# A change to a kernel

A Trainium2 kernel in raw Bass. Each change is traced through the code before it is run; then its result is given, and at the end why.

## The inputs

From the reference program:

~~~python
kernel_name = 'mk_gnn_resnorm_d1_gnn_r8_71a1ea'
~~~

The reference program's inputs, by name, type and shape:

~~~text
x: float32 [12500, 16]
src: int32 [400000]
dst: int32 [400000]
edge_attr_13: float32 [400000, 13]
L0_gnn_fnet_w1: float32 [13, 32]
L0_gnn_fnet_b1: float32 [32]
L0_gnn_fnet_w2: float32 [32, 256]
L0_gnn_fnet_b2: float32 [256]
L0_gnn_gru_w_ih: float32 [48, 16]
L0_gnn_gru_w_hh: float32 [48, 16]
L0_gnn_gru_b_ih: float32 [48]
L0_gnn_gru_b_hh: float32 [48]
~~~

## The kernel

This version passes the check below. Parts that the changes do not touch are left out, as marked.

~~~python
from contextlib import ExitStack
import concourse.bass as bass
from concourse import mybir
P = 128
BANK = 512
F32 = mybir.dt.float32
I32 = mybir.dt.int32
U32 = mybir.dt.uint32
ALU = mybir.AluOpType
ACT = mybir.ActivationFunctionType
AX_X = mybir.AxisListType.X
WIN = 10
SPAN = 144
XWIN = 64
TPB = 16
BPS = 4
TPS = TPB * BPS
HT = 8
HPB = TPB // HT
HPS = TPS // HT
# ... lines 21 to 23 left out
TQ = TPB // 2
BPR = 2
QUADS = 4
QS = 32
CNT = 32
ONES = 32
SPLIT = 4
# ... lines 31 to 38 stand in the diff
PARTS = 2
LOW_BITS = 12
AR = 25
KB = 4
I16 = mybir.dt.int16
F32R = mybir.dt.float32r
def pe_tiles(rnd, k):
    first, some = sum(BY_PE[rnd][:k]), BY_PE[rnd][k]
    return [(first + j, sum(GT[:k + 1]) - some + j, HT * (k + 1) - some + j) for j in range(some)]
def gnn_program(nc, x, x_t, src_tiles, src_pe_rows, src_pe_cols, dst_rows, dst_tiles, ef_t, w1_diag, w2_io, w2_oi,
                ih_t, hh_t, gate_b, out):
    N, C = x.shape
    NSUP = dst_rows.shape[0]
# ... lines 52 to 56 left out
    CA = C + 1
    EDGE_TILES = 3125
    NBLK = NSUP * BPS
    NR = NBLK // BPR
    TPR = TPB * BPR
    NT = NSUP * TPS
    PAIRS = NSUP // 2
    PROWS = XWIN + HA
    GROUP = TQ * WIN
    Q = N // QUADS
    KP = N // (KB * AR)
    RP = 125
    RJ = Q // RP
    ROUNDS = 2
    JW = BANK // P
    STEPS = [(RP * j, RP * min(JW, RJ - j), j, min(JW, RJ - j)) for j in range(0, RJ, JW)]
# ... lines 73 to 81 left out
    def ring(rnd, i, par):
        whole = rnd * NSUP + par
        return whole % 2, i + (whole // 2 + 1)
# ... lines 85 to 88 left out
    def landed(rnd, i, par, b, half):
        buf, _ = ring(rnd, i, par)
# ... lines 91 to 93 left out
        first = pool_tiles(rnd, 0, b, half) - usual if par == 0 else 0
        last = pool_tiles(rnd, NSUP - 1, b, half) - usual if isinstance(i, int) and i == PAIRS else 0
        return i * (16 * usual) + 16 * (earlier + usual + first + last)
    def keys_use(rnd, i, par):
        buf, use = ring(rnd, i, par)
        return use - sum(ring(r, 0, 0)[0] == buf for r in range(rnd + 1))
# ... lines 100 to 102 left out
    def pe_total(rnd):
        return (NSUP - 1) * sum(sum(BY_PE[r]) for r in range(rnd))
    def pe_count(rnd, s, n):
        return pe_total(rnd) + (s - 1) * sum(BY_PE[rnd]) + n
    def pe_slot(rnd, par, n):
        return ((par + 1) * sum(BY_PE[rnd]) + n) % 2
# ... lines 109 to 111 left out
    low_d = nc.dram_tensor("low_d", [NR, BPR], F32, kind="Internal").ap()
# ... lines 113 to 115 left out
    shift_d = nc.dram_tensor("shift_d", [TQ, NR, 2 * BPR], F32, kind="Internal").ap()
    with ExitStack() as ctx:
        def sb(name, shape, dt=F32):
            return ctx.enter_context(nc.sbuf_tensor(name, shape, dt))
        def ps(name, shape):
            return ctx.enter_context(nc.psum_tensor(name, shape, F32))
        def sem(name):
            return ctx.enter_context(nc.semaphore(name))
# ... lines 124 to 128 left out
        bias = sb("bias", [P, 6])
        bias_rz = sb("bias_rz", [P, 2])
        spread_of = sb("spread_of", [P, QUADS])
        ident = sb("ident", [P, P])
        iota = sb("iota", [P, SPAN])
        lane = sb("lane", [GROUP, 1])
# ... lines 135 to 152 stand in the diff
        xg = sb("xg", [P, 2, TPS, CA])
        rel = sb("rel", [P, NT])
        fan = sb("fan", [P, 2, HT, CA, WIN])
        shared = sb("shared", [P, max(CA * BPS * TQ * WIN, 8 * GW + QUADS * RJ * C)])
        pev = shared[:, 0:CA * BPS * TQ * WIN].rearrange("p (i t n) -> p i t n", i=CA, n=WIN)
# ... lines 158 to 160 left out
        place = sb("place", [GROUP, 2 * BPS, SPAN])
        acc_all = sb("acc_all", [P, N + SPAN])
        acc = acc_all[0:CNT + C, :]
# ... lines 164 to 166 left out
        rel_x = sb("rel_x", [P, 1])
        h_xt = sb("h_xt", [HA, P])
        prod_x = sb("prod_x", [P, C, C])
        msg_x = sb("msg_x", [P, CNT + C])
        hot_x = sb("hot_x", [P, XWIN])
# ... lines 172 to 182 stand in the diff
        deg = counts[0:ONES + 1, 0:GW]
        share = counts[0:ONES + 1, GW:GW + NS * P].rearrange("k (c p) -> k c p", c=NS)
        spare = shared[:]
# ... lines 186 to 198 stand in the diff
                              for m in range(4))
        rows = spare[0:RP, 8 * GW:8 * GW + QUADS * RJ * C].rearrange(
            "p (q j c) -> p q j c", q=QUADS, j=RJ)
        cent = fan[:].rearrange("p k a b c -> p (k a b c)")[0:RP, 0:QUADS * RJ * C].rearrange(
            "p (q j c) -> p q j c", q=QUADS, j=RJ)
        ps_all = ps("ps_all", [P, 8 * BANK])
        ps_p = [ps_all[:, b * BANK:(b + 1) * BANK] for b in (0, 1)]
        ps_h = ps_all[:, 2 * BANK:3 * BANK]
        ps_g = [ps_all[:, b * BANK:b * BANK + AR * C] for b in (3, 6)]
        ps_agg = ps_all[:, 4 * BANK:5 * BANK]
        ps_x = ps_all[:, 4 * BANK:5 * BANK]
# ... lines 210 to 216 stand in the diff
        def ps_window(b, bank=5):
            return ps_all[:, bank * BANK + (b % 2) * SPAN:bank * BANK + (b % 2 + 1) * SPAN]
        s_net = sem("s_net")
        s_gru = sem("s_gru")
        s_dst = sem("s_dst")
# ... lines 222 to 230 left out
        s_iota = sem("s_iota")
        s_ident = sem("s_ident")
        s_tab = sem("s_tab")
# ... lines 234 to 239 left out
        s_xg = [[[sem(f"s_xg{k}_{b}_{f}") for f in range(HPB)] for b in range(BPS)] for k in range(2)]
        s_src = sem("s_src")
        s_key = sem("s_key")
        s_key_d = sem("s_key_d")
        s_keys = [sem(f"s_keys{k}") for k in range(2)]
# ... lines 245 to 250 stand in the diff
        s_xg_pe = sem("s_xg_pe")
        s_h = sem("s_h")
        s_relu = sem("s_relu")
        s_h_out = [sem(f"s_h_out{k}") for k in range(2)]
        s_h_in = [sem(f"s_h_in{k}") for k in range(2)]
# ... lines 256 to 301 left out
        def node_rows(table, c):
            off, w, _, jn = STEPS[c]
            return table.rearrange("(q n) c -> q n c", q=QUADS)[:, off:off + w, :].rearrange(
                "q (p j) c -> p q (j c)", j=jn)
        def step_rows(t, c):
            _, _, j, jn = STEPS[c]
# ... lines 308 to 314 left out
        def for_supers(eng, emit, many=1):
            first = 1 + (PAIRS - 1) % many
# ... lines 317 to 324 left out
        def is_first(i, par):
            return isinstance(i, int) and i == 0 and par == 0
        def is_last(i):
            return isinstance(i, int) and i == PAIRS
# ... lines 329 to 335 left out
        def wait_pos(eng, s, value):
            if not (isinstance(value, int) and value <= 0):
                eng.wait_ge(s, value)
        @block.sync
        def _(sp):
            for rnd in range(ROUNDS):
                def emit(i, par, rnd=rnd):
                    sup = 2 * i + par
                    done = rnd * NSUP + sup - 1
                    buf, _ = ring(rnd, i, par)
                    wait_pos(sp, s_super, done)
                    sp.dma_start(idx[:, buf, :], src_tiles[bass.ds(sup * P, P), :]).then_inc(s_idx[buf], 16)
                    if is_first(i, par) and rnd == 0:
                        sp.wait_ge(s_dst_nat, 16)
                    if rnd == 0:
                        wait_pos(sp, s_h, done * HPS)
                        sp.dma_start(ef[:, buf], ef_t[bass.ds(sup, 1)].rearrange("a r k e -> r (a k) e")).then_inc(
                            s_ef[buf], 16)
                    if is_first(i, par) and rnd == 0:
                        sp.dma_start(src_row.bitcast(I32), src_pe_rows).then_inc(s_src, 16)
                        sp.dma_start(src_col.bitcast(I32), src_pe_cols).then_inc(s_src, 16)
                        sp.dma_start(nodes_f[0],
                                     x.rearrange("(p n) c -> p (n c)", p=KP)).then_inc(s_node, 16)
                        sp.wait_ge(s_key, 1)
                        sp.dma_start(key_d, key_out).then_inc(s_key_d, 16)
                        sp.wait_ge(s_key_d, 16)
                    if not is_last(i):
                        sp.dma_start(keys[:, 1 - buf, :],
                                     key_d[bass.ds(sup + 1, 1), :].to_broadcast([P, TG * P])).then_inc(
                                         s_keys[1 - buf], 16)
                    if rnd == 0 and not is_first(i, par):
                        sp.wait_ge(s_relu, sup * HPS)
                        sp.dma_start(h_d[bass.ds(sup - 1, 1)].rearrange("a p w -> p (a w)"),
                                     h_sb[:, 1 - buf].rearrange("p t k -> p (t k)")).then_inc(s_h_out[1 - buf], 16)
                    if rnd > 0:
                        if is_first(i, par):
                            sp.wait_ge(s_h_out[0], 16 * (PAIRS + 1))
                            sp.wait_ge(s_h_out[1], 16 * PAIRS)
                        sp.wait_ge(s_p, done * QPS)
                        if isinstance(i, int) and i == 0 and par == 1:
                            sp.wait_ge(s_parts, rnd + 1)
                        sp.dma_start(h_sb[:, buf].rearrange("p t k -> p (t k)"),
                                     h_d[bass.ds(sup, 1)].rearrange("a p w -> p (a w)")).then_inc(s_h_in[buf], 16)
                    if is_first(i, par) and rnd > 0:
                        sp.wait_ge(s_g, pe_total(rnd))
                        sp.wait_ge(s_table, 16 * NS * rnd)
                        sp.dma_start(nodes_f[1],
                                     table2.rearrange("(p n) c -> p (n c)", p=KP)).then_inc(s_node, 16)
                for_supers(sp, emit)
                if rnd == 0:
                    for q in range(QUADS):
                        lo = QS * q + C
                        sp.dma_start(mh[lo:lo + C, 0:Q], x_t[:, q * Q:(q + 1) * Q]).then_inc(s_mh, 16)
                    sp.wait_ge(s_relu, NSUP * HPS)
                    last_buf, _ = ring(0, PAIRS, 0)
                    sp.dma_start(h_d[NSUP - 1], h_sb[:, last_buf].rearrange("p t k -> p (t k)")).then_inc(s_h_out[last_buf], 16)
                    sp.wait_ge(s_end, 1)
                    sp.dma_start(deg_d.unsqueeze(0), acc[CNT:CNT + 1, 0:N]).then_inc(s_deg_d, 16)
                    sp.wait_ge(s_deg_d, 16)
                    for q in range(QUADS):
                        whole = (NS - 1) * GW
                        sp.dma_start(deg[q * 8:q * 8 + NS - 1, :],
                                     deg_d[q * Q:q * Q + whole].rearrange("(c w) -> c w", w=GW)).then_inc(s_deg, 16)
                        sp.dma_start(deg[q * 8 + NS - 1:q * 8 + NS, 0:Q - whole],
                                     deg_d[q * Q + whole:(q + 1) * Q].unsqueeze(0)).then_inc(s_deg, 16)
            sp.wait_ge(s_super, ROUNDS * NSUP - 1)
            sp.wait_ge(s_p, (ROUNDS * NSUP - 1) * QPS)
            for c in range(NS):
                sp.dma_start(step_rows(xrows, c), node_rows(x, c)).then_inc(s_xrows, 16)
            sp.wait_ge(s_y, 1)
            for c in range(SPLIT):
                sp.dma_start(node_rows(out, c), step_rows(rows, c)).then_inc(s_out, 16)
            sp.wait_ge(s_out, 16 * NS)
            sp.wait_ge(s_table, 16 * NS * (ROUNDS - 1))
        @block.gpsimd
        def _(pool):
            pool.iota(lane[0:WIN, :], [[1, 1]], base=0, channel_multiplier=1,
# ... lines 413 to 419 stand in the diff
            pool.affine_select(out=ident[:], in_=ident[:], compare_op=ALU.not_equal, fill=1.0, base=0,
                               pattern=[[-1, P]], channel_multiplier=1).then_inc(s_ident, 1)
            for rnd in range(ROUNDS):
                rows_of = x if rnd == 0 else table2
                if rnd > 0:
                    pool.wait_ge(s_table, 16 * NS * rnd)
                def emit(i, par, rnd=rnd, rows_of=rows_of):
                    sup = 2 * i + par
                    buf, use = ring(rnd, i, par)
                    pool.wait_ge(s_idx[buf], 16 * use)
                    wait_pos(pool, s_super, rnd * NSUP + sup - 1)
                    for b in range(BPS):
                        for half in range(HPB):
                            behind = 2 * (b * HPB + half - LEAD + 1)
                            if not (rnd == 0 and isinstance(i, int) and i == 0):
                                wait_pos(pool, s_p, (rnd * NSUP + sup) * QPS + behind)
                                pool.nop(nofuse=True)
                            for at in pool_places(rnd, sup, b, half):
# ... lines 438 to 449 left out
                if rnd == ROUNDS - 1:
                    pool.wait_ge(s_rstd, 1)
                    pool.tensor_tensor(rows[:, :, SPLIT * JW:], cent[:, :, SPLIT * JW:],
                                       stat[:, 0, :, SPLIT * JW:].unsqueeze(3).to_broadcast(
                                           [RP, QUADS, RJ - SPLIT * JW, C]), ALU.mult).then_inc(s_y_pool, 1)
                if rnd < ROUNDS - 1:
# ... lines 456 to 459 left out
                    pool.memset(acc[:, N:N + SPAN], 0.0).then_inc(s_zero, 1)
        @block.scalar
        def _(act):
            act.wait_ge(s_idx[0], 16)
            act.dma_start(dst_nat[0:NR, :], dst_rows.rearrange("s (b e) -> (s b) e", e=TPR * P)).then_inc(s_dst_nat, 16)
            act.wait_ge(s_fill, FILLED_NET)
            act.dma_start(w1_sb[:], w1_diag).then_inc(s_net, 16)
            for j in range(2):
                act.dma_start(w2s[j * XWIN:j * XWIN + HA, :, j * C:(j + 1) * C], w2_io).then_inc(s_net, 16)
            act.dma_start(w2_sb[:], w2_oi).then_inc(s_net, 16)
            act.wait_ge(s_iota, 1)
            for t in range(1, TQ):
                act.dma_start(lane[t * WIN:(t + 1) * WIN, :], lane[0:WIN, :]).then_inc(s_lane, 16)
            act.wait_ge(s_dst_nat, 16)
            act.dma_start(dst_sb, dst_tiles).then_inc(s_dst, 16)
            act.wait_ge(s_base, 1)
            act.dma_start(base_d, base[:]).then_inc(s_base_d, 16)
            act.dma_start(low_d, low_less[:]).then_inc(s_base_d, 16)
# ... lines 478 to 484 stand in the diff
            act.dma_start(meta_d.rearrange("k (r b) -> r k b", b=BPR), meta_w[:]).then_inc(s_meta_w, 16)
            act.wait_ge(s_meta_w, 32)
            act.dma_start(meta[0:1, 0:2 * NBLK], meta_d.rearrange("k n -> (k n)").unsqueeze(0)).then_inc(s_meta, 16)
            for t in range(TQ):
                act.dma_start(slot_of[t * WIN:(t + 1) * WIN, :],
                              shift_d[t].rearrange("r g -> (r g)").unsqueeze(0)
                              .to_broadcast([WIN, NSUP * 2 * BPS])).then_inc(s_slot, 16)
            act.wait_ge(s_fill, FILLED_GRU)
            for q in range(QUADS):
# ... lines 494 to 497 left out
                act.dma_start(bias[h_of, :], gate_b).then_inc(s_gru, 16)
            def relu(sup, buf, k):
                act.wait_ge(s_h, sup * HPS + k + 1)
                act.activation(h_sb[:, buf, k * HT:(k + 1) * HT, :].rearrange("p t k -> p (t k)"),
                               ps_h[:, 0:HT * HA], ACT.Relu).then_inc(s_relu, 1)
            def keep_products(rnd, quad, b, k, times=1):
                ci = CA if rnd == 0 else C
                act.wait_ge(s_p, quad + 1)
                bank = ps_p[k % 2][0:PROWS, 0:2 * CA * WIN].rearrange(
                    "p (u i n) -> p u i n", u=2, i=CA)[:, :, 0:ci, :]
                at = b * TQ + 2 * k
                act.copy(pev[0:PROWS, 0:ci, at:at + 2, :].rearrange("p i u n -> p u i n"),
# ... lines 510 to 513 left out
                act.copy(agg_sb[:, 0:kinds, :].rearrange("p k g -> p (k g)"),
                         ps_agg[:, 0:kinds * GROUP]).then_inc(s_agg_sb, 1)
            def keep_turned(rnd, sup):
                kinds = 2 if rnd == 0 else 1
                act.wait_ge(s_turn, sup + 1)
# ... lines 519 to 524 stand in the diff
                    last = act.copy(mh[QS * q:QS * q + C, off:off + w],
                                    acc[0:C, q * Q + off:q * Q + off + w])
                last.then_inc(s_pack, 1)
            def to_rows(rnd, c):
                k = rnd * NS + c + 1
# ... lines 530 to 534 left out
                act.wait_ge(s_rows, rnd * NS + c + 1)
                act.activation(step_rows(rows, c), step_rows(cent, c), ACT.Square).then_inc(s_sq, 1)
            for k in range(HPS):
                relu(0, 0, k)
            act.wait_ge(s_iota, 2)
# ... lines 540 to 550 stand in the diff
                            if not is_empty(i, par, b * HPB + half):
                                after = halves_done(i, par, b * HPB + half) - 1
                                for k in range(half * QPB // HPB, (half + 1) * QPB // HPB):
                                    ends = (k + 1) % (QPB // HPB) == 0
                                    keep_products(rnd, sup * QPS + b * QPB + k, b, k,
                                                  times=1 + ends * after * (QPB // HPB))
                            if b == 1 and half == 1 and not is_first(i, par):
                                keep_turned(rnd, sup - 1)
                            if rnd == 0 and not is_last(i):
# ... lines 560 to 565 stand in the diff
                act.wait_ge(s_gru, 16 * GRU_LOADS)
                act.activation(warm[:], bias[:, 0:1], ACT.Sigmoid)
                act.wait_ge(s_end, rnd + 1)
                pack(rnd, 0)
                pack(rnd, 1)
                for c, (off, w, _, _) in enumerate(STEPS):
# ... lines 572 to 575 left out
                    act.activation(r_q[:, c % 2, 0:w], ps_all[:, R_BANK:R_BANK + w], ACT.Sigmoid,
                                   bias=bias_rz[:, 0:1])
                    act.activation(z_q[:, c % 2, 0:w], ps_all[:, Z_BANK:Z_BANK + w], ACT.Sigmoid,
                                   bias=bias_rz[:, 1:2]).then_inc(s_rz, 1)
# ... lines 580 to 582 left out
                    act.activation(n_q[:, c % 2, 0:w], t_q[:, c % 2, 0:w], ACT.Tanh,
                                   bias=bias[:, 2:3]).then_inc(s_n, 1)
# ... lines 585 to 590 left out
            act.activation(stat[:, 1], stat[:, 0], ACT.Sqrt, bias=eps[0:RP, :],
                           scale=1.0 / C).then_inc(s_sd, 1)
# ... lines 593 to 596 left out
        def _(pe):
            pe.wait_ge(s_net, 16 * NET_LOADS)
            def hidden(rnd, i, par, sup, k):
                buf, use = ring(rnd, i, par)
                if k == 0:
                    pe.wait_ge(s_ef[buf], 16 * use)
                wait_pos(pe, s_relu, sup * HPS + k)
                pe.matmul(ps_h[:, 0:HT * HA], ef[:, buf, k, :], w1_sb[:],
                          start=True, stop=True).then_inc(s_h, 1)
            def gather_rows(rnd, par, s, k):
                for j, (n, _, _) in enumerate(pe_tiles(rnd, k)):
                    count, slot = pe_count(rnd, s, n), pe_slot(rnd, par, n)
                    pe.wait_ge(s_src_hot, count + 1)
# ... lines 610 to 616 stand in the diff
                cols = (CA if rnd == 0 else C) * WIN
                pe.wait_ge(s_fan, sup * HPS + b * HPB + half + 1)
                for k in range(half * QPB // HPB, (half + 1) * QPB // HPB):
                    quad = sup * QPS + b * QPB + k
                    wait_pos(pe, s_pev, quad - 1)
                    for u in range(2):
                        for j in range(2):
                            t = 2 * j + u
                            last = pe.matmul(
                                ps_p[k % 2][j * XWIN:j * XWIN + HA, u * CA * WIN:u * CA * WIN + cols],
# ... lines 627 to 629 left out
                    ends = (k + 1) % (QPB // HPB) == 0
                    last.then_inc(s_p, 1 + ends * after * (QPB // HPB))
            def aggregate(rnd, sup):
                pe.wait_ge(s_pev, (sup + 1) * QPS)
                pe.wait_ge(s_super, sup + 1)
                for i in range(C):
                    for b in range(BPS):
                        last = pe.matmul(ps_agg[b * 2 * C:(b + 1) * 2 * C, 0:GROUP], w2s[0:PROWS, i, :],
                                         pev[0:PROWS, i, b * TQ:(b + 1) * TQ, :].rearrange("p t n -> p (t n)"),
                                         start=(i == 0), stop=(i == C - 1))
                if rnd == 0:
                    for b in range(BPS):
                        last = pe.matmul(ps_agg[b * 2 * C:(b + 1) * 2 * C, GROUP:2 * GROUP], pick[0:PROWS, :],
                                         pev[0:PROWS, C, b * TQ:(b + 1) * TQ, :].rearrange("p t n -> p (t n)"),
                                         start=True, stop=True)
                last.then_inc(s_agg, 1)
            def turn(rnd, sup):
                pe.wait_ge(s_agg_sb, sup + 1)
                for kind in range(2 if rnd == 0 else 1):
                    lo = 2 * GROUP + kind * P
                    last = pe.matmul(ps_agg[0:GROUP, lo:lo + P], agg_sb[:, kind, :], ident[:],
                                     start=True, stop=True)
                last.then_inc(s_turn, 1)
            def scatter(rnd, sup, pair, bank=5):
# ... lines 654 to 658 left out
                for b in (2 * pair, 2 * pair + 1):
                    for j in range(2):
                        last = pe.matmul(ps_window(b, bank)[0:rows_out, :], agg_t[:, 2 * b + j, 0:rows_out],
                                         place[:, 2 * b + j, :], start=(j == 0), stop=(j == 1))
                last.then_inc(s_sc, 1)
# ... lines 664 to 672 left out
            for rnd in range(ROUNDS):
                if rnd > 0:
                    pe.wait_ge(s_rows, NS * rnd)
                def emit(i, par, rnd=rnd):
                    s = 2 * i + par
                    sup = rnd * NSUP + s
                    buf, _ = ring(rnd, i, par)
                    if rnd == 0:
                        pe.wait_ge(s_relu, (sup + 1) * HPS)
# ... lines 682 to 725 left out
                pe.wait_ge(s_picked, pe_total(rnd + 1))
                scatter(rnd, rnd * NSUP + NSUP - 1, 1, bank=6)
                pe.wait_ge(s_gru, 16 * GRU_LOADS)
                pe.wait_ge(s_relu, NSUP * HPS)
                pe.wait_ge(s_agg_t, (rnd + 1) * NSUP)
                def transposes(c):
                    off, w, _, jn = STEPS[c]
# ... lines 733 to 735 left out
                    for j in range(jn):
                        col = TR_BANK0 + (c % 2) * BANK + j * P
                        nodes = mh[:, off:off + w].rearrange("c (p j) -> c j p", j=jn)[:, j, :]
                        last = pe.matmul(ps_all[0:RP, col:col + P], nodes,
                                         (ident if rnd < ROUNDS - 1 else center)[:], start=True, stop=True)
                    last.then_inc(s_tr, 1)
# ... lines 742 to 769 left out
        def _(dve):
            links = [0]
            def link(ins):
                links[0] += 1
                ins.then_inc(s_link, 1)
                dve.wait_ge(s_link, links[0])
# ... lines 776 to 783 left out
            for j in range(2):
                dve.memset(pick[j * XWIN + HID:j * XWIN + HA, j * C:(j + 1) * C], 1.0)
# ... lines 786 to 788 left out
            dve.memset(xg[:, :, :, C:CA], 1.0)
            dve.memset(agg_t[:], 0.0)
            dve.wait_ge(s_dst_nat, 16)
            by_tile = dst_nat[0:NR, :].rearrange("s (t e) -> s t e", t=TPR)
            dve.tensor_reduce(lo_hi[:, 0, :], by_tile, AX_X, ALU.min).then_inc(s_tab, 1)
            dve.tensor_reduce(lo_hi[:, 1, :], by_tile, AX_X, ALU.max).then_inc(s_tab, 1)
            dve.wait_ge(s_tab, 2)
            def by_block(t):
                return t.rearrange("s (b t) -> s b t", b=BPR)
            dve.tensor_reduce(low[:], by_block(lo_hi[:, 0, :]), AX_X, ALU.min).then_inc(s_tab, 1)
            dve.wait_ge(s_tab, 3)
# ... lines 800 to 808 stand in the diff
            link(dve.scalar_tensor_tensor(out=base[:], in0=shift[:], scalar=float(SPAN - WIN) + 0.5, in1=base[:],
                                          op0=ALU.is_ge, op1=ALU.mult))
            link(dve.tensor_tensor(base[:], lo_hi[:, 0, :], base[:], ALU.subtract))
            dve.drain().then_inc(s_base, 1)
            for j in range(2):
# ... lines 814 to 831 stand in the diff
            def key_of(key, src, whole):
                link(dve.tensor_scalar(whole.bitcast(I32), src.bitcast(I32), 0.5, 1.0 / AR, ALU.add, ALU.mult))
                link(dve.tensor_scalar(key, whole.bitcast(I32), float(AR), None, ALU.mult))
                link(dve.tensor_tensor(whole, src.bitcast(I32), key, ALU.subtract))
                link(dve.tensor_scalar(whole, whole, 0.0, float(AR), ALU.is_lt, ALU.mult))
                link(dve.tensor_tensor(key, key, whole, ALU.subtract))
            def split_nodes(rnd):
                dve.wait_ge(s_node, 16 * (rnd + 1))
                for lo in range(0, KB * AR * C, BANK):
                    w = min(BANK, KB * AR * C - lo)
                    whole, upper = nodes_f[rnd][:, lo:lo + w], upper_f[rnd][:, 0:w]
                    link(dve.tensor_scalar(upper.bitcast(U32), whole.bitcast(U32), LOW_BITS, LOW_BITS,
                                           ALU.logical_shift_right, ALU.logical_shift_left))
                    dve.tensor_copy(nodes_part[0][:, lo:lo + w], upper)
                    link(dve.tensor_tensor(nodes_part[1][:, lo:lo + w], whole, upper, ALU.subtract))
                dve.drain().then_inc(s_parts, 1)
            key_of(key_row, src_row, whole_row)
# ... lines 849 to 854 left out
            def relative(lo, hi):
# ... lines 856 to 859 left out
                at, more = cut(rel), prod_x[:].rearrange("p a b -> p (a b)")[:, 0:(hi - lo) * TPB]
                dve.tensor_tensor(at, cut(dst_sb), cut(base_b), ALU.subtract)
                link(dve.tensor_tensor(in_tiles(more), in_tiles(cut(base_b)),
                                       low_b[:, lo:hi].unsqueeze(2).to_broadcast([P, hi - lo, TPB]), ALU.subtract))
                link(dve.scalar_tensor_tensor(out=more, in0=at, scalar=float(WIN) - 0.5, in1=more,
                                              op0=ALU.is_ge, op1=ALU.mult))
                link(dve.tensor_tensor(at, at, more, ALU.add))
            relative(0, AHEAD)
            dve.wait_ge(s_meta, 16)
            dve.tensor_reduce(meta[0:1, 2 * NBLK:2 * NBLK + NSUP],
                              meta[0:1, NBLK:2 * NBLK].rearrange("a (s b) -> a s b", b=BPS), AX_X,
                              ALU.max).then_inc(s_more, 1)
            dve.wait_ge(s_more, 1)
            dve.wait_ge(s_slot, 16 * TQ)
# ... lines 874 to 881 stand in the diff
            sums_x = dve.alloc_register("sums_x")
            dve.reg_mov(sums_x, 0)
            start_x = dve.alloc_register("start_x")
            near = iota_ps[:, 0:WIN].unsqueeze(1).to_broadcast([P, HT, WIN])
            def one_hot(s, b, half, times=1):
                col = s * TPS + (b * TPB + half * HT)
                dve.tensor_tensor(hot[:, half], near,
                                  rel[:, bass.ds(col, HT)].unsqueeze(2).to_broadcast([P, HT, WIN]),
                                  ALU.is_equal).then_inc(s_hot, times)
            def spread(rnd, i, par, sup, b, half):
                buf, _ = ring(rnd, i, par)
                at = b * TPB + half * HT
                ci = CA if rnd == 0 else C
                dve.wait_ge(s_hot, sup * HPS + b * HPB + half + 1)
                wait_pos(dve, s_p, sup * QPS + (b * HPB + half - 1) * (QPB // HPB))
                dve.wait_ge(s_xg[buf][b][half], landed(rnd, i, par, b, half))
                if not is_first(i, par):
                    dve.wait_ge(s_xg_pe, pe_count(rnd, 2 * i + par, sum(BY_PE[rnd][:b * HPB + half + 1])))
                dve.tensor_tensor(fan[:, half, :, 0:ci, :],
                                  xg[:, buf, at:at + HT, 0:ci].unsqueeze(3).to_broadcast([P, HT, ci, WIN]),
                                  hot[:, half].unsqueeze(2).to_broadcast([P, HT, ci, WIN]),
                                  ALU.mult).then_inc(s_fan, halves_done(i, par, b * HPB + half))
            def rows_hot(rnd, s):
                wait_pos(dve, s_picked, pe_count(rnd, s, 0))
# ... lines 906 to 938 stand in the diff
                                  slot_of[:, bass.ds(s * 2 * BPS, 2 * BPS)].unsqueeze(2).to_broadcast(
                                      [GROUP, 2 * BPS, SPAN]),
                                  ALU.is_equal).then_inc(s_place, 1)
            def add_windows(rnd, s, sup, pair):
                rows_out = CNT + C if rnd == 0 else C
                for b in (2 * pair, 2 * pair + 1):
# ... lines 945 to 948 left out
                    window = acc[0:rows_out, bass.ds(start, SPAN)]
                    dve.tensor_tensor(window, window, ps_window(b)[0:rows_out, :], ALU.add).then_inc(s_add, 1)
            for rnd in range(ROUNDS):
# ... lines 952 to 954 left out
                def emit(i, par, rnd=rnd):
                    s = 2 * i + par
                    sup = rnd * NSUP + s
                    buf, _ = ring(rnd, i, par)
                    for b in range(BPS):
                        for half in range(HPB):
                            k = b * HPB + half
                            if not is_empty(i, par, k):
                                spread(rnd, i, par, sup, b, half)
                            if k + 1 < HPS:
                                if not is_empty(i, par, k + 1):
                                    one_hot(s, (k + 1) // HPB, (k + 1) % HPB, halves_done(i, par, k + 1))
                            elif not is_last(i):
# ... lines 968 to 989 stand in the diff
                                    relative(lo, min(NBLK, lo + CHUNK))
                            if not is_first(i, par):
                                if b == 1 and half == 0:
                                    places(s - 1, sup - 1)
# ... lines 994 to 1000 stand in the diff
                                          min_val=0, max_val=N // XWIN + 1)
                    with dve.If(more > 0):
                        if rnd == 0:
                            dve.wait_ge(s_relu, (sup + 1) * HPS)
# ... lines 1005 to 1008 left out
                        with dve.Fori(0, BPS) as b:
                            n_x = dve.value_load(meta[0:1, bass.ds(s * BPS + b + NBLK, 1)],
                                                 min_val=0, max_val=N // XWIN + 1)
                            with dve.If(n_x > 0):
                                start = dve.value_load(meta[0:1, bass.ds(s * BPS + b, 1)],
                                                       min_val=0, max_val=N)
                                with dve.Fori(0, TPB) as t:
# ... lines 1016 to 1018 left out
                                    dve.tensor_copy(x_x[:], xg[:, buf, bass.ds(b * TPB + t, 1), 0:C].rearrange(
# ... lines 1020 to 1049 left out
                if rnd == 0:
                    dve.wait_ge(s_h, NSUP * HPS)
# ... lines 1052 to 1058 left out
                last = rnd * NSUP + NSUP - 1
# ... lines 1060 to 1063 left out
                for b in range(BPS):
                    if b % 2 == 0:
                        dve.wait_ge(s_sc, 2 * last + b // 2 + 1)
                    wait_pos(dve, s_add, last * BPS + b)
                    window = acc[0:rows_out, bass.ds(starts[b], SPAN)]
                    dve.tensor_tensor(window, window, ps_window(b, 5 if b < 2 else 6)[0:rows_out, :],
                                      ALU.add).then_inc(s_add, 1)
                dve.drain().then_inc(s_end, 1)
                def mean(c):
                    off, w, _, _ = STEPS[c]
# ... lines 1074 to 1078 left out
                def before_n(c):
# ... lines 1080 to 1085 left out
                    dve.tensor_tensor(t, t, ps_all[:, IN_BANK:IN_BANK + w], ALU.add).then_inc(s_pre, 1)
                def new_h(c):
                    off, w, _, _ = STEPS[c]
# ... lines 1089 to 1092 left out
                    dve.tensor_tensor(h, n, t, ALU.add).then_inc(s_new, 1)
                def residual(c):
                    dve.wait_ge(s_tr, rnd * NS + c + 1)
                    dve.tensor_tensor(step_rows(cent, c), step_bank(c), step_rows(xrows, c), ALU.add).then_inc(s_rows, 1)
                def deviation(c):
                    _, _, j, jn = STEPS[c]
                    dve.wait_ge(s_sq, c + 1)
                    dve.tensor_reduce(stat[:, 0, :, j:j + jn], step_rows(rows, c), AX_X, ALU.add).then_inc(s_var, 1)
                if rnd == 0:
                    dve.wait_ge(s_gru, 16 * GRU_LOADS)
                    dve.wait_ge(s_mh, 16 * QUADS)
# ... lines 1104 to 1116 left out
                    dve.wait_ge(s_deg, 16 * 2 * QUADS)
# ... lines 1118 to 1137 left out
            dve.reciprocal(stat[:, 0], stat[:, 1]).then_inc(s_rstd, 1)
# ... lines 1139 to 1142 left out
def kernel(x, src, dst, edge_attr_13, L0_gnn_fnet_w1, L0_gnn_fnet_b1, L0_gnn_fnet_w2, L0_gnn_fnet_b2,
# ... lines 1144 to 1149 left out
    N, C = x.shape
# ... lines 1151 to 1154 left out
    NSUP = -(-E // SE)
# ... lines 1156 to 1193 left out
~~~

## The check

Each version is built for the chip and then run in the instruction-level simulator with its race detector on. The run must end, and the outputs must be finite and agree with the reference within bounds. A version can fail by a data race, a semaphore race, a deadlock, NaN or inf, wrong values, a read of memory that it has not written, or a refusal by the build. The simulator fills memory that was never written with NaN and refuses most reads of bytes that still belong to an earlier tile.

## Change 1, to the kernel above

~~~diff
--- before.py
+++ after.py
@@ -31,8 +31,9 @@
 AHEAD = 2 * BPS
 CHUNK = 12
 LN_EPS = 1e-5
-BY_PE = ((2, 3, 2, 2, 3, 2, 3, 2), (3, 3, 2, 2, 3, 2, 3, 2))
+BY_PE = ((3, 3, 2, 3, 3, 2, 3, 2), (3, 3, 3, 3, 3, 2, 3, 2))
 LEAD = 3
+LATE, EARLY = 0, 2
 PE_PAIRS = 7
 GT = [max(r[k] for r in BY_PE) for k in range(HPS)]
 TG = sum(GT)
@@ -135,18 +136,13 @@
         eps = sb("eps", [P, 1])
         center = sb("center", [P, P])
         warm = sb("warm", [P, 1])
-        lo_hi = sb("lo_hi", [NR, 2, TPR])
         low = sb("low", [NR, BPR])
         low_less = sb("low_less", [NR, BPR])
         base = sb("base", [NR, TPR])
         shift = sb("shift", [NR, TPR])
-        over = sb("over", [NR, TPR])
-        far = sb("far", [NR, TPR])
-        far_i = sb("far_i", [NR, TPR], I32)
         perm = sb("perm", [NR, TQ, 2 * BPR])
         meta_w = sb("meta_w", [NR, 2, BPR], I32)
         meta = sb("meta", [1, 2 * NBLK + NSUP], I32)
-        low_b = sb("low_b", [P, NBLK])
         idx = sb("idx", [P, 2, TPS], I32)
         ef = sb("ef", [EFR, 2, HPS, P])
         h_sb = sb("h_sb", [P, 2, TPS, HA])
@@ -172,11 +168,18 @@
         keys = sb("keys", [P, 2, TG * P], I16)
         at_pe = sb("at_pe", [P, NSUP * TG])
         parts = sb("parts", [P, PARTS, KB, AR * C], F32R)
-        src_hot = sb("src_hot", [P, 2, max(GT), KB, P], F32R)
+        src_hot = sb("src_hot", [P, 2, KB, max(GT) * P], F32R)
+        neg_key = sb("neg_key", [P, KB])
         at_hot = sb("at_hot", [P, TG, AR])
-        picked = sb("picked", [P, 2, C, AR])
-        stat = sb("stat", [RP, 2, QUADS, RJ])
+        picked = sb("picked", [P, 3, C, AR])
+        stat_all = sb("stat_all", [P, 2, QUADS, RJ])
         dst_nat = acc_all[:, 0:TPR * P].bitcast(I32)
+        rest = acc_all[0:NR, (2 * TPR + 32) * P:(2 * TPR + 32) * P + 5 * TPR]
+        lo_hi = rest[:, 0:2 * TPR].rearrange("s (k t) -> s k t", k=2)
+        over, far = (rest[:, m * TPR:(m + 1) * TPR] for m in (2, 3))
+        far_i = rest[:, 4 * TPR:5 * TPR].bitcast(I32)
+        stat = stat_all[0:RP]
+        low_b = stat_all[:].rearrange("p k q j -> p (k q j)")[:, 0:NBLK]
         base_b = mh[:]
         dst_sb = rel[:].bitcast(I32)
         counts = ef[:].rearrange("r a k e -> r (a k e)")
@@ -186,13 +189,13 @@
         h_flat = h_sb[:, 0].rearrange("p t k -> p (t k)")
         xrows = h_flat[0:RP, 0:QUADS * RJ * C].rearrange(
             "p (q j c) -> p q j c", q=QUADS, j=RJ)
-        src_row, whole_row = (spare[0:NSUP, m * TG * P:(m + 1) * TG * P] for m in range(2))
+        src_row, whole_row = spare[0:NSUP, 0:TG * P], acc_all[0:NSUP, 0:TG * P]
         stages = (acc_all[0:KP, TPR * P:], h_flat[0:KP, :])
         nodes_f = [t[:, 0:KB * AR * C] for t in stages]
         upper_f = [t[:, KB * AR * C:KB * AR * C + BANK] for t in stages]
         nodes_part = [parts[0:KP, m].rearrange("p k w -> p (k w)") for m in range(PARTS)]
         key_row, src_col, key_col = (acc_all[0:p, (TPR + m) * P:(TPR + m) * P + w] for p, m, w in
-                                     ((NSUP, 20, TG * P), (P, 42, NSUP * TG), (P, 52, NSUP * TG)))
+                                     ((NSUP, 20, TG * P), (P, 44, NSUP * TG), (P, 54, NSUP * TG)))
         whole_col = at_pe[:]
         key_out = src_row.bitcast(I16)[:, 0:TG * P]
         r_q, z_q, t_q, n_q = (spare[:, m * 2 * GW:(m + 1) * 2 * GW].rearrange("p (k w) -> p k w", k=2)
@@ -210,7 +213,6 @@
         iota_ps = ps_all[:, 7 * BANK:7 * BANK + SPAN]
         hot = ps_all[:, 7 * BANK + SPAN:7 * BANK + SPAN + 2 * HT * WIN].rearrange(
             "p (k t n) -> p k t n", k=2, n=WIN)
-        iota_key = ps_all[:, 7 * BANK + 480:7 * BANK + 480 + KB]
         R_BANK, Z_BANK, IN_BANK, HN_BANK, TR_BANK0 = (BANK * b for b in range(5))
         ps_inv = ps_all[:, 6 * BANK:7 * BANK]
         I_N, R, Z, H_N = range(4)
@@ -245,6 +247,7 @@
         s_node = sem("s_node")
         s_parts = sem("s_parts")
         s_at_hot = sem("s_at_hot")
+        s_src_far = sem("s_src_far")
         s_src_hot = sem("s_src_hot")
         s_g = sem("s_g")
         s_picked = sem("s_picked")
@@ -413,7 +416,7 @@
                       allow_small_or_imprecise_dtypes=True).then_inc(s_iota, 1)
             pool.iota(iota[:], [[1, SPAN]], base=0, channel_multiplier=0,
                       allow_small_or_imprecise_dtypes=True).then_inc(s_iota, 1)
-            pool.iota(picked[:, 0, 0, 0:KB], [[AR, KB]], base=0, channel_multiplier=AR * KB,
+            pool.iota(neg_key[:], [[-AR, KB]], base=0, channel_multiplier=-AR * KB,
                       allow_small_or_imprecise_dtypes=True).then_inc(s_iota, 1)
             pool.memset(ident[:], 0.0)
             pool.drain()
@@ -478,7 +481,7 @@
             act.wait_ge(s_base_d, 32)
             act.dma_start(base_b, base_d.rearrange("r t -> (r t)").unsqueeze(0)
                           .to_broadcast([P, NT])).then_inc(s_base_b, 16)
-            act.dma_start(low_b[:], low_d.rearrange("r t -> (r t)").unsqueeze(0)
+            act.dma_start(low_b, low_d.rearrange("r t -> (r t)").unsqueeze(0)
                           .to_broadcast([P, NBLK])).then_inc(s_base_b, 16)
             act.wait_ge(s_tab, 11)
             act.dma_start(shift_d.rearrange("t r g -> r t g"), perm[:]).then_inc(s_meta_w, 16)
@@ -519,6 +522,21 @@
                 act.copy(agg_t[:].rearrange("p g (a k c) -> p g a k c", a=3, k=1)[:, :, 0:2 * kinds - 1:2, 0, :],
                          ps_agg[0:GROUP, 2 * GROUP:2 * GROUP + kinds * P].rearrange(
                              "p (k g c) -> p g k c", k=kinds, c=C)).then_inc(s_agg_t, 1)
+            def src_hots(rnd, i, par, s, k):
+                buf, use = ring(rnd, i, par)
+                first, some = sum(GT[:k + 1]) - BY_PE[rnd][k], BY_PE[rnd][k]
+                if k == 0:
+                    act.wait_ge(s_keys[buf], 16 * keys_use(rnd, i, par))
+                if k > 1:
+                    act.wait_ge(s_g, pe_count(rnd, s, sum(BY_PE[rnd][:k - 1])))
+                else:
+                    wait_pos(act, s_g, pe_count(rnd, s, 0) - (1 - k) * (0 if isinstance(s, int) and s == 1 else BY_PE[rnd][HPS - 1]))
+                for kb in range(KB):
+                    act.activation(src_hot[:, k % 2, kb, 0:some * P], keys[:, buf, first * P:(first + some) * P],
+                                   ACT.Abs, bias=neg_key[:, kb:kb + 1]).then_inc(s_src_far, 1)
+                act.wait_ge(s_src_far, KB * (HPS * (rnd * (NSUP - 1) + s - 1) + k + 1))
+                hot_of = src_hot[:, k % 2, :, 0:some * P]
+                act.activation(hot_of, hot_of.bitcast(F32), ACT.Relu, bias=1.0, scale=-1.0).then_inc(s_src_hot, some)
             def pack(rnd, c):
                 off, w, _, _ = STEPS[c]
                 for q in range(QUADS - 1):
@@ -540,11 +558,14 @@
             act.wait_ge(s_parts, 1)
             act.copy(acc_all[0:CNT + C, :], iota[0:CNT + C, 0:1].to_broadcast([CNT + C, N + SPAN])).then_inc(s_acc, 1)
             act.wait_ge(s_key_d, 16)
+            act.wait_ge(s_iota, 3)
             for rnd in range(ROUNDS):
                 def emit(i, par, rnd=rnd):
                     sup = rnd * NSUP + 2 * i + par
                     buf, _ = ring(rnd, i, par)
                     for b in range(BPS):
+                        if b == 0 and not is_last(i):
+                            src_hots(rnd, i + par, 1 - par, 2 * i + par + 1, 0)
                         if b == 0 and not is_first(i, par):
                             keep_agg(rnd, sup - 1)
                         for half in range(HPB):
@@ -560,6 +581,8 @@
                                 if b == 0 and half == 0:
                                     wait_pos(act, s_h_out[1 - buf], 16 * (i + par))
                                 relu(sup + 1, 1 - buf, b * HPB + half)
+                            if not is_last(i) and b * HPB + half + 1 < HPS:
+                                src_hots(rnd, i + par, 1 - par, 2 * i + par + 1, b * HPB + half + 1)
                 for_supers(act, emit)
                 keep_agg(rnd, rnd * NSUP + NSUP - 1)
                 keep_turned(rnd, rnd * NSUP + NSUP - 1)
@@ -610,7 +633,7 @@
                     wait_pos(pe, s_picked, count - 1)
                     for kb in range(KB):
                         for m in range(PARTS):
-                            last = pe.matmul(ps_g[slot], src_hot[0:KP, k % 2, j, kb, :], parts[0:KP, m, kb, :],
+                            last = pe.matmul(ps_g[slot], src_hot[0:KP, k % 2, kb, j * P:(j + 1) * P], parts[0:KP, m, kb, :],
                                              start=(kb == 0 and m == 0), stop=(kb == KB - 1 and m == PARTS - 1))
                     last.then_inc(s_g, 1)
             def products(rnd, sup, buf, b, half, after):
@@ -800,9 +823,9 @@
             low_t = low[:].unsqueeze(2).to_broadcast([NR, BPR, TPB])
             dve.tensor_tensor(by_block(shift[:]), by_block(lo_hi[:, 0, :]), low_t,
                               ALU.subtract).then_inc(s_tab, 1)
-            dve.tensor_tensor(by_block(far[:]), by_block(lo_hi[:, 1, :]), low_t,
+            dve.tensor_tensor(by_block(far), by_block(lo_hi[:, 1, :]), low_t,
                               ALU.subtract).then_inc(s_tab, 1)
-            dve.tensor_tensor(over[:], lo_hi[:, 1, :], lo_hi[:, 0, :], ALU.subtract).then_inc(s_tab, 1)
+            dve.tensor_tensor(over, lo_hi[:, 1, :], lo_hi[:, 0, :], ALU.subtract).then_inc(s_tab, 1)
             dve.wait_ge(s_tab, 6)
             dve.tensor_scalar(low_less[:], low[:], -float(XWIN), None, ALU.add)
             link(dve.tensor_scalar(base[:], shift[:], float(XWIN), None, ALU.add))
@@ -814,18 +837,18 @@
                 dve.tensor_copy(
                     perm[:].rearrange("s (k u) (b j) -> s b k u j", u=2, j=2)[:, :, :, :, j],
                     shift[:].rearrange("s (b k j u) -> s b k j u", b=BPR, j=2, u=2)[:, :, :, j, :])
-            link(dve.tensor_scalar(over[:], over[:], float(WIN) - 0.5, None, ALU.is_ge))
-            link(dve.scalar_tensor_tensor(out=over[:], in0=shift[:], scalar=float(SPAN - WIN) + 0.5, in1=over[:],
+            link(dve.tensor_scalar(over, over, float(WIN) - 0.5, None, ALU.is_ge))
+            link(dve.scalar_tensor_tensor(out=over, in0=shift[:], scalar=float(SPAN - WIN) + 0.5, in1=over,
                                           op0=ALU.is_ge, op1=ALU.max))
-            link(dve.scalar_tensor_tensor(out=far[:], in0=far[:], scalar=float(XWIN), in1=over[:],
+            link(dve.scalar_tensor_tensor(out=far, in0=far, scalar=float(XWIN), in1=over,
                                           op0=ALU.add, op1=ALU.mult))
-            dve.tensor_copy(far_i[:], far[:]).then_inc(s_tab, 1)
+            dve.tensor_copy(far_i, far).then_inc(s_tab, 1)
             dve.tensor_copy(meta_w[:, 0, :], low[:]).then_inc(s_tab, 1)
             dve.wait_ge(s_tab, 8)
-            dve.tensor_scalar(far_i[:], far_i[:], XWIN.bit_length() - 1, None,
+            dve.tensor_scalar(far_i, far_i, XWIN.bit_length() - 1, None,
                               ALU.logical_shift_right).then_inc(s_tab, 1)
             dve.wait_ge(s_tab, 9)
-            dve.tensor_reduce(meta_w[:, 1, :], by_block(far_i[:]), AX_X, ALU.max).then_inc(s_tab, 1)
+            dve.tensor_reduce(meta_w[:, 1, :], by_block(far_i), AX_X, ALU.max).then_inc(s_tab, 1)
             dve.wait_ge(s_tab, 10)
             dve.drain().then_inc(s_tab, 1)
             dve.wait_ge(s_src, 32)
@@ -874,8 +897,7 @@
             dve.wait_ge(s_lane, 16 * (TQ - 1))
             link(dve.tensor_scalar(slot_of[:], slot_of[:], lane[:, 0:1], None, ALU.add))
             dve.drain()
-            dve.wait_ge(s_iota, 3)
-            dve.tensor_copy(iota_key, picked[:, 0, 0, 0:KB])
+            dve.wait_ge(s_iota, 2)
             link(dve.tensor_copy(iota_ps, iota[:]))
             tiles_x = dve.alloc_register("tiles_x")
             dve.reg_mov(tiles_x, 0)
@@ -906,33 +928,25 @@
                 dve.tensor_tensor(at_hot[:], iota_ps[:, 0:AR].unsqueeze(1).to_broadcast([P, TG, AR]),
                                   at_pe[:, bass.ds(s * TG, TG)].unsqueeze(2).to_broadcast([P, TG, AR]),
                                   ALU.is_equal).then_inc(s_at_hot, 1)
-            def src_hots(rnd, i, par, s, k):
-                buf, use = ring(rnd, i, par)
-                if k == 0:
-                    dve.wait_ge(s_keys[buf], 16 * keys_use(rnd, i, par))
-                for j, (_, u, _) in enumerate(pe_tiles(rnd, k)):
-                    dve.tensor_tensor(src_hot[:, k % 2, j],
-                                      keys[:, buf, u * P:(u + 1) * P].unsqueeze(1).to_broadcast([P, KB, P]),
-                                      iota_key.unsqueeze(2).to_broadcast([P, KB, P]),
-                                      ALU.is_equal).then_inc(s_src_hot, 1)
             def early(rnd, k):
                 return pe_tiles(rnd, k)[:-2]
             def late(rnd, k):
                 return pe_tiles(rnd, k)[-2:]
-            def pick_rows(rnd, par, s, tiles):
-                for n, u, _ in tiles:
+            def pick_rows(rnd, par, s, tiles, place):
+                for j, (n, u, _) in enumerate(tiles):
                     if n == 0:
                         dve.wait_ge(s_at_hot, rnd * (NSUP - 1) + s)
-                    slot = pe_slot(rnd, par, n)
                     dve.wait_ge(s_g, pe_count(rnd, s, n) + 1)
-                    wait_pos(dve, s_xg_pe, pe_count(rnd, s, n) - 1)
-                    dve.tensor_tensor(picked[:, slot], ps_g[slot].rearrange("p (a c) -> p c a", a=AR),
+                    wait_pos(dve, s_xg_pe, pe_count(rnd, s, n - j))
+                    dve.tensor_tensor(picked[:, place + j], ps_g[pe_slot(rnd, par, n)].rearrange("p (a c) -> p c a", a=AR),
                                       at_hot[:, u].unsqueeze(1).to_broadcast([P, C, AR]),
                                       ALU.mult).then_inc(s_picked, 1)
-            def keep_rows(rnd, par, s, buf, tiles):
-                for n, _, at in tiles:
-                    dve.wait_ge(s_picked, pe_count(rnd, s, n) + 1)
-                    dve.tensor_reduce(xg[:, buf, at, 0:C], picked[:, pe_slot(rnd, par, n)], AX_X, ALU.add).then_inc(s_xg_pe, 1)
+            def keep_rows(rnd, par, s, buf, tiles, place):
+                if tiles:
+                    (n, _, at), many = tiles[0], len(tiles)
+                    dve.wait_ge(s_picked, pe_count(rnd, s, n) + many)
+                    dve.tensor_reduce(xg[:, buf, at:at + many, 0:C], picked[:, place:place + many], AX_X,
+                                      ALU.add).then_inc(s_xg_pe, many)
             def places(s, sup):
                 wait_pos(dve, s_sc, 2 * sup)
                 dve.tensor_tensor(place[:], iota_ps[0:GROUP].unsqueeze(1).to_broadcast([GROUP, 2 * BPS, SPAN]),
@@ -968,22 +982,21 @@
                                 one_hot(s + 1, 0, 0)
                             if k > 0:
                                 if not is_last(i):
-                                    keep_rows(rnd, 1 - par, s + 1, 1 - buf, early(rnd, k - 1))
-                                    pick_rows(rnd, 1 - par, s + 1, late(rnd, k - 1))
+                                    keep_rows(rnd, 1 - par, s + 1, 1 - buf, early(rnd, k - 1), EARLY)
+                                    pick_rows(rnd, 1 - par, s + 1, late(rnd, k - 1), LATE)
                             elif not is_first(i, par):
-                                keep_rows(rnd, par, s, buf, early(rnd, HPS - 1))
-                                pick_rows(rnd, par, s, late(rnd, HPS - 1))
+                                keep_rows(rnd, par, s, buf, early(rnd, HPS - 1), EARLY)
+                                pick_rows(rnd, par, s, late(rnd, HPS - 1), LATE)
                             if not is_last(i):
                                 if k == 0:
                                     rows_hot(rnd, s + 1)
                                 if is_first(i, par) and k == 0 and rnd > 0:
                                     split_nodes(rnd)
-                                src_hots(rnd, i + par, 1 - par, s + 1, k)
                             if k > 0:
                                 if not is_last(i):
-                                    keep_rows(rnd, 1 - par, s + 1, 1 - buf, late(rnd, k - 1))
+                                    keep_rows(rnd, 1 - par, s + 1, 1 - buf, late(rnd, k - 1), LATE)
                             elif not is_first(i, par):
-                                keep_rows(rnd, par, s, buf, late(rnd, HPS - 1))
+                                keep_rows(rnd, par, s, buf, late(rnd, HPS - 1), LATE)
                             if rnd == 0 and isinstance(i, int) and i == 0:
                                 lo = AHEAD + (par * HPS + k) * CHUNK
                                 if lo < NBLK:
@@ -994,7 +1007,7 @@
                                 if b == 3:
                                     add_windows(rnd, s - 1, sup - 1, half)
                             if not is_last(i):
-                                pick_rows(rnd, 1 - par, s + 1, early(rnd, k))
+                                pick_rows(rnd, 1 - par, s + 1, early(rnd, k), EARLY)
                     if is_first(i, par) and rnd == 0:
                         dve.wait_ge(s_acc, 1)
                     more = dve.value_load(meta[0:1, bass.ds(s + 2 * NBLK, 1)],
~~~

### Trace

1. Hunks in order.
 - BY_PE grows; LATE, EARLY = 0, 2 are new.
 - lo_hi, over, far, far_i and low_b lose their own tensors. They become views of acc_all (`rest`) and stat_all.
 - src_hot becomes [P, 2, KB, 3*P]; neg_key is new; picked gets three places; stat is a slice of stat_all.
 - whole_row moves into acc_all; src_col and key_col move to 44 and 54.
 - iota_key (PSUM bank 7) goes; s_src_far is new.
 - Pool's third iota fills neg_key.
 - src_hots moves from VectorE to ScalarE (Abs, then Relu), with waits on s_keys, s_g and s_src_far.
 - gather_rows indexes the new src_hot layout.
 - VectorE set-up drops `[:]` on the views and waits s_iota 2.
 - pick_rows and keep_rows work in places; keep_rows reduces several tiles at once.

2. Constants. Row sums are 21 and 22, and GT = (3,3,3,3,3,2,3,2), so TG = 22. EDGE_TILES = 3125 and TPS = 64 give 49 supers. NSUP-1 = 48 is even, so pe_slot still equals the parity of pe_count.

3. Does the acc_all layout overlap itself? TPR = 32.
 - key_row is 6656..9472, src_col 9728..10806 (49*22 = 1078), key_col 11008..12086, rest 12288..12448.
 - whole_row is 0..2816, over dst_nat. The printed reductions of dst_nat precede key_of on the same queue.
 - The end, 12448, needs N+144 columns. The old key_col end, 84*128+980 = 11732, with KP <= 128 and N a multiple of 500, leaves N as 12000 or 12500. N is 12500 by the printed shape of x; 12500 fits and 12000 would not. 400000 edges over 12500 nodes is an even 32, so the bounds likely hold.

4. Are the one-hots right? neg_key[p, kb] = -(25*kb + 100*p). Keys are multiples of 25, so Abs gives 0 or at least 25, and Relu(1-x) gives exactly 1 or 0. Coarser F32R rounding cannot turn 25 into anything below 1. The Trainium skill's ScalarE page gives func(scale*in+bias), with Abs and Relu as filler in every set. ScalarE waits s_iota 3 before the loop, so neg_key is written before it is read. The values close.

5. Count s_src_far. Each call adds KB = 4. For rnd 0, s 1, k 0 the wait is 4; for k 7 it is 32; for s 2, k 0 it is 36; the last, rnd 1, s 48, k 7, is 4*8*96 = 3072. Each equals all increments so far, so Relu reads finished Abs data.

6. Is src_hot[k%2] free when rewritten? For k = 2 the wait is pe_count(s, 3): group 0 done. For k = 1 it is every gather of s-1. For k = 0 it is that less 2, so group 6 done. At s = 1 of round 1 it is pe_total(1) = 48*21 = 1008. Reuse is ordered.

7. Places in picked. A group of three has early [tile 0] at place 2 and late [1, 2] at places 0, 1. A group of two has no early tile. The pick waits s_xg_pe >= pe_count(n-j), so the preceding list is reduced first. The reduce waits s_picked up to its last tile. Program order is keep early(k-1), pick late(k-1), keep late(k-1), pick early(k), so nothing waits on a later instruction of its own queue. PE tile n needs tile n-2 picked; tile 2 of a group needs the early pick at the same step. No cycle appears among the printed lines.

8. What ordering went with the removed VectorE src_hots? In round 1 the old queue ran `split_nodes(rnd)` and then `src_hots(rnd, i + par, ...)`, whose increments of s_src_hot released PE. Thus s_src_hot also said that `nodes_part`, views of parts, had been rewritten.

9. Follow round 1, super 0, k = 0 now. gather_rows prints two waits before its matmul: `pe.wait_ge(s_src_hot, count + 1)` with count = 1008, and `wait_pos(pe, s_picked, count - 1)`, 1007. The second was met in round 0. The first comes from ScalarE, after s_keys and s_g >= 1008. SP loads those keys in emit(0,0) before it starts the `nodes_f[1]` DMA. So src_hot can be ready before table2 has even arrived.

10. Does another route order PE after the split? `pe.wait_ge(s_rows, NS * rnd)` is met by round 0's `to_rows` steps, before the split. The products of k = 0 wait on s_fan, which comes from `spread`; in VectorE order that stands before split_nodes. s_parts reaches 2 after the split; its printed waiters are ScalarE (value 1, before the loop) and SP at par = 1 (value 2). PE has none in the printed lines. VectorE's later `pick_rows` waits for s_g, which is the opposite direction.

11. Result for parts: VectorE writes `parts[0:KP, m]` in round 1 while PE's matmul reads `parts[0:KP, m, kb, :]` for s = 1, with no edge either way. In round 0 ScalarE's `act.wait_ge(s_parts, 1)` stands before the loop, so that round is ordered. Lines 682 to 725 of PE's emit are left out; the old code needed no wait there.

12. keys also changed reader. SP in emit(2,·) waits s_super for super 0 and then overwrites the keys that held super 1. ScalarE reads them at k = 7 during super 0. On VectorE, step 7 picks only late(6), and early(7) is empty because BY_PE ends in 2, so VectorE can finish super 0 without any proof of the k = 7 Abs. SP's other waits (s_h >= 8, s_relu >= 8) concern earlier work. The DMA write against that ScalarE read is also unordered as printed; the s_super increment itself lies in left-out lines.

13. The other moved buffers: low_b in stat_all is read by relative during round 0, while stat is first written in the last round. src_hot's F32R readers are unchanged in shape, [KP, P]. Net SBUF growth is about 2 KB per partition, a small amount.

14. Weighing: the one-hot values, the counts and the places hold. Two orderings that VectorE's queue supplied were lost when src_hots moved: keys against the reload, met early in round 0, and parts against round 1's split. The engines run independently, so a race detector should report unordered accesses before any comparison. Stale parts would otherwise yield wrong values. A data race is the forecast, with doubt only from left-out waits.

Verdict before the run: it fails with a data race (chance of passing: 14 in 100).

### Result

The version failed with a data race.

~~~text
RaceCondition: Single-core race (core 0)
WRITE(keys) without proper synchronization with prior op READ(keys) which is Activation instruction #109, but this WRITE is only synchronized with Activation instructions through #102. The current op is SDMA packets on HWDGE queue of SP (qSPDynamicHW) engines 0,1,2,3,4,5,6,7,8,9,10,11,12,13,14,15 (#13 on engine 0).
Prior Instruction I-2094 : ACT Activation out=[dt.float32r@src_hot_set+2688:[[3072, 128], [1, 256]]] in=[dt.int16@keys_set+5376:[[5632, 128], [1, 256]], dt.float32@neg_key_set+3:[[4, 128], [1, 1]], 1, 0] func=ActivationFunctionType.Abs  update:S[s_src_far]++1
Current Instruction I-100 :  SP DMACopy out=[dt.int16@keys_set+2816:[[5632, 128], [1, 2816]], R64[SP_bcreg0_lo:SP_bcreg0_hi]] in=[dt.int16@key_d_set:R[SP_tmp_98][[0, 128], [1, 2816]], R64[SP_bcreg0_lo:SP_bcreg0_hi]] queue=qSPDynamicHW mode=Copy oob_is_err=True cce_op=AluOpType.bypass single_packet=False ant_dge_precooked=True  update:S[s_keys1]+=16
~~~

## Why change 1 failed

Another version passed the same check. Against the failing version:

~~~diff
--- before.py
+++ after.py
@@ -363,6 +363,7 @@
                         sp.dma_start(key_d, key_out).then_inc(s_key_d, 16)
                         sp.wait_ge(s_key_d, 16)
                     if not is_last(i):
+                        wait_pos(sp, s_src_hot, pe_total(rnd) if is_first(i, par) else pe_count(rnd, sup, 0))
                         sp.dma_start(keys[:, 1 - buf, :],
                                      key_d[bass.ds(sup + 1, 1), :].to_broadcast([P, TG * P])).then_inc(
                                          s_keys[1 - buf], 16)
~~~

The message names a read and a write of `keys`. The read is ScalarE's `ACT.Abs`. Offset 5376 = 2816 + 20*128 gives buffer 1 and `first` = 20, so k = 7; `neg_key_set+3` and output 2688 = 1536 + 3*384 give kb = 3. The write is SP's reload at 2816, the start of buffer 1; it likely comes in super 2, bringing in row 3.

Before that reload SP has waited `wait_pos(sp, s_super, done)` with done = 1, s_h at 8 and, one super earlier, s_relu at 8. None covers the k = 7 Abs. VectorE's last step of super 0 picks late(6), which proves only the k = 6 one-hots; early(7) is empty. This fits #102 against #109: likely Relu of k = 6, two copies, one relu, then four Abs. Earlier, VectorE itself read `keys`, so its queue came before s_super, whose increment is left out (likely VectorE's).

The added wait asks for pe_count(0, 2, 0) = 21, every s_src_hot of s = 1. Relu waits for s_src_far first, so all Abs reads are over: a cure. The deciding rule is the Trainium skill's big-picture page: engines run in parallel and synchronize only through semaphores. A chip could read overwritten keys too (not run).

The trace in hindsight. The forecast was right, and step 12 decided it, with the pair and the k = 7 proof gap. Its false words are "SP in emit(2,·)": `sup = 2 * i + par`, so super 2 is emit(1, 0). Steps 8 to 11 and 14 name a second race on `parts`, and step 11's "with no edge either way" rests on PE's left-out emit lines. The repair adds nothing between split_nodes and PE, so the passing version has the same printed lines there and passed; an ordering likely stands in the left-out lines. Step 14's "Two orderings that VectorE's queue supplied were lost" is thus shown for `keys` alone.

To carry over. When the reader of a double-buffered tile moves to another engine, check what the refilling DMA's waits prove about the new reader's last read, here the last group of a super, whose product no later pick in that super consumes.
